# A change to a kernel

A Trainium2 kernel in raw Bass. Each change is traced through the code before it is run; then its result is given, and at the end why.

## The inputs

From the reference program:

~~~python
kernel_name = 'mk_macaron_d1_jaxref_r8_c379bd'
_drawn_inputs = setup_inputs
def setup_inputs(seed: int=0):
    np.random.seed(seed)
    _w = jnp.asarray
    def _L0_attn_setup():
        import jax, jax.numpy as jnp
        import numpy as np
        import math
        DIM = 128
        NUM_HEADS = 16
        HEAD_DIM = DIM // NUM_HEADS
        MAX_BIAS = 8.0
        SCALE = HEAD_DIM ** (-0.5)
        def _alibi_slopes(n):
            def pow2(n):
                start = 2.0 ** (-2.0 ** (-(math.log2(n) - 3)))
                return [start * start ** i for i in range(n)]
            if math.log2(n).is_integer():
                return pow2(n)
            c = 2 ** math.floor(math.log2(n))
            return pow2(c) + _alibi_slopes(2 * c)[0::2][:n - c]
        def _rotate_half(t):
            t1, t2 = jnp.split(t, 2, axis=-1)
            return jnp.concatenate([-t2, t1], axis=-1)
        key = jax.random.key(seed)
        k1, k2, k3, k4 = jax.random.split(key, 4)
        B, N, C = (2, 256, DIM)
        x = jax.random.normal(k1, (B, N, C), dtype=jnp.float32)
        qkv_w = jax.random.normal(k2, (3 * C, C), dtype=jnp.float32) * C ** (-0.5)
        proj_w = jax.random.normal(k3, (C, C), dtype=jnp.float32) * C ** (-0.5)
        proj_b = jax.random.normal(k4, (C,), dtype=jnp.float32) * 0.01
        slopes = jnp.asarray(np.array(_alibi_slopes(NUM_HEADS), dtype=np.float32))
        return {'x': x, 'qkv_w': qkv_w, 'proj_w': proj_w, 'proj_b': proj_b, 'slopes': slopes}
    _L0_attn_in = _L0_attn_setup()
    def _L0_ffn_setup():
        import jax, jax.numpy as jnp
        import numpy as np
        D = 128
        F = 352
        E = 8
        TOP_K = 2
        key = jax.random.key(seed)
        ks = jax.random.split(key, 6)
        std = 0.02
        x = jax.random.normal(ks[0], (2, 256, D), dtype=jnp.float32)
        router_w = jax.random.normal(ks[1], (D, E), dtype=jnp.float32) * std
        w1 = jax.random.normal(ks[2], (E, D, F), dtype=jnp.float32) * std
        v1 = jax.random.normal(ks[3], (E, D, F), dtype=jnp.float32) * std
        w2 = jax.random.normal(ks[4], (E, F, D), dtype=jnp.float32) * std
        bias = jnp.zeros((D,), dtype=jnp.float32)
        return {'x': x, 'router_w': router_w, 'w1': w1, 'v1': v1, 'w2': w2, 'bias': bias}
    _L0_ffn_in = _L0_ffn_setup()
    _d = {'L0_attn_x': _L0_attn_in['x'], 'L0_attn_qkv_w': _L0_attn_in['qkv_w'], 'L0_attn_proj_w': _L0_attn_in['proj_w'], 'L0_attn_proj_b': _L0_attn_in['proj_b'], 'L0_attn_slopes': _L0_attn_in['slopes'], 'L0_ffn_router_w': _L0_ffn_in['router_w'], 'L0_ffn_w1': _L0_ffn_in['w1'], 'L0_ffn_v1': _L0_ffn_in['v1'], 'L0_ffn_w2': _L0_ffn_in['w2'], 'L0_ffn_bias': _L0_ffn_in['bias']}
    _x0 = _d['L0_attn_x']
    _d['L0_attn_x'] = jax.random.normal(jax.random.fold_in(jax.random.key(seed), 1), (8, 256, 128), dtype=_x0.dtype)
    del _x0
    return _d
def setup_inputs(seed=0):
    import zlib
    import numpy as np
    out = dict(_drawn_inputs(seed))
    spreads = {'L0_ffn_bias': (0.0, 0.1)}
    factors = {'L0_attn_proj_b': 5.756,
     'L0_ffn_router_w': 8.0,
     'L0_ffn_w1': 8.0,
     'L0_ffn_v1': 8.0,
     'L0_ffn_w2': 8.0}
    for name, (base, spread) in spreads.items():
        noise = np.random.default_rng([zlib.crc32(name.encode()), seed]).standard_normal(out[name].shape)
        drawn = base * np.exp(spread * noise) if base else spread * noise
        out[name] = jnp.asarray(drawn.astype(out[name].dtype))
    for name, factor in factors.items():
        out[name] = (out[name] * factor).astype(out[name].dtype)
    return out
~~~

## The kernel

This version passes the check below. Parts that the changes do not touch are left out, as marked.

~~~python
from contextlib import ExitStack
import concourse.bass as bass
from concourse import mybir
F32 = mybir.dt.float32
F32R = mybir.dt.float32r
BF16 = mybir.dt.bfloat16
U32 = mybir.dt.uint32
I32 = mybir.dt.int32
ALU = mybir.AluOpType
ACT = mybir.ActivationFunctionType
AX = mybir.AxisListType
B, N, D = 8, 256, 128
P = 128
TB = N // P
NT = B * TB
# ... lines 16 to 29 left out
RUNS = [(0, FIRST[1]), (FIRST[1], sum(NB))]
# ... lines 31 to 37 left out
ZR = ZG + 1 + SPARE
SCRAP = 2 * B * N
YP_ROWS = SCRAP + P * ZR
PAIRS = [(0, 0), (1, 0), (2, 0), (0, 1), (1, 1), (0, 2)]
SPREAD = P // HD
FAR = len(PAIRS)
NEAR = 32
FARS = N // NEAR - 1
ROWS_LANDED = 16 * (4 * 3 + 1)
FV = N + NEAR * (FARS - 1)
FK = NEAR * (FARS - 1)
S2_ROWS = P
S1_ROWS = S2_ROWS - 2
VW = 32
RING = 3
CQ, CK, CV, CP, CR, CEND = 0, 128, 256, 384, 512, 520
GROUP_OF = [FIRST_G[p] + i // GS for p in range(3) for i in range(NB[p])]
SLOT = [GS * (FIRST_G[p] + i // GS) % XB + i % GS for p in range(3) for i in range(NB[p])]
LANDED = [16 * SLOT[:n + 1].count(SLOT[n]) for n in range(sum(NB))]
BEFORE = [max((m for m in range(n) if SLOT[m] == SLOT[n]), default=None) for n in range(sum(NB))]
GROUP = [[n for n in range(sum(NB)) if GROUP_OF[n] == g] for g in range(sum(NGS))]
# ... lines 59 to 73 stand in the diff
    first = [0] * 16 + [0, 1, 2, 4, 5, 6, 8, 9, 10, 12, 13, 14, 16]
    return range(first[n], first[n + 1]) if 16 <= n < 28 else range(0)
def near_parts(n):
    at = [2, 3, 4, 5, 9, 10, 11, 12, 16, 17, 18, 19, 20, 21, 22, 23]
    return [at.index(n)] if n in at else []
def macaron(nc, x, small_w, w1, v1, w2, ffn_bias, proj_b, slopes, ident, dist, dist_t, rope, expert_ids,
            far, ones_rows, out):
    ctx = ExitStack()
    with ctx:
        ctx.enter_context(nc.allow_low_precision(reason="exact splits"))
        def sb(name, shape, dt=F32):
            return ctx.enter_context(nc.sbuf_tensor(name, shape, dt))
        def sem(name):
            return ctx.enter_context(nc.semaphore(name))
        def sems(name, n):
            return [ctx.enter_context(nc.semaphore(f"{name}{i}")) for i in range(n)]
        xres = sb("xres", [P, NT, D])
        wu = sb("wu", [D, E, 4 * F], F32R)
        wd = sb("wd", [P, E, 3, D])
        wsm = sb("wsm", [D, CEND])
        ml = wd[96:96 + H, 0:2, 2, :].bitcast(BF16)
# ... lines 95 to 108 left out
        zero_rows1 = qk_f[:, 10224:10224 + ZR * XW].rearrange("p (z w) -> p z w", w=XW)
        xT1 = [qk_f[:, 512 * i:512 * i + 512] for i in range(2)]
        vaug = sb("vaug", [P, RING, TB, H, HD + 1])
        rope_sb = sb("rope_sb", [P, 2, N])
        idn, idn3 = sb("idn", [P, P]), sb("idn3", [P, P // NEAR * (P + NEAR)], BF16)
        xbT = sb("xbT", [P, 4, GS * P], F32R)
        xbT_hi, xbT_lo = [xbT[:, 0], xbT[:, 1]], [xbT[:, 2], xbT[:, 3]]
        xbT_flat = xbT[:, :, :].rearrange("p a n -> p (a n)")
        xd_hi, xd_lo = xbT_flat[:, 0:DT * P], xbT_flat[:, DT * P:2 * DT * P]
        lev = sb("lev", [P, 3, 2, N], BF16)
        far_l = lev[0:H, :, 0, :]
        xn2 = sb("xn2", [P, 2, TB, XW])
        scr = sb("scr", [P, 3336])
        def cut(a, n):
            return scr[:, a:a + n]
        xb = cut(0, XB * XW).rearrange("p (s d) -> p s d", s=XB)
        gel = cut(776, 2 * F).rearrange("p (s f) -> p s f", s=2)
        hid = cut(1480, 2 * F).rearrange("p (s f) -> p s f", s=2)
        hTs = cut(2184, 2 * 384).rearrange("p (s f) -> p s f", s=2)
        ysb = cut(2952, YS * P).rearrange("p (s d) -> p s d", s=YS)
        rc = cut(0, 2 * N).rearrange("p (s n) -> p s n", s=2)
# ... lines 130 to 135 stand in the diff
        xn2_again = cut(2816, 2 * TB * XW).rearrange("p (s t w) -> p s t w", s=2, t=TB)
        dgel = [cut(2312 + 512 * i, 512) for i in range(2)]
        dhid = [cut(776 + 512 * i, 512) for i in range(3)] + [vaug[:, :, :, :, :].rearrange("p r t h d -> p (r t h d)")[:, 0:512]]
        rc_e = stage[:, 2048:2560].rearrange("p (s n) -> p s n", s=2)
        rsn_e = stage[:, 2560:3072].rearrange("p (s n) -> p s n", s=2)
        xT_e = stage[:, 3072:3328]
        xnat_e = stage[:, 3328:3584].rearrange("p (t d) -> p t d", t=TB)
        late = stage[:, 0:NT * 2 * D].rearrange("p (b k t d) -> p b k t d", b=B, k=2, t=TB)
        dest = sb("dest", [P, sum(NB)], U32)
        oT_l = qk_f[:, 10240:10752]
        xT_l = qk_f[:, 10752:11008]
        att_l = qk_f[:, 11008:11264].rearrange("p (t d) -> p t d", t=TB)
        xn2_again_l = qk_f[:, 11264:11264 + 2 * TB * XW].rearrange("p (s t w) -> p s t w", s=2, t=TB)
        gd = stage[:, 5888:5888 + DT * E].rearrange("p (t e) -> p t e", t=DT)
        hbias, pbias = sb("hbias", [P, D]), sb("pbias", [P, D])
        tri, ones = sb("tri", [P, P], BF16), sb("ones", [P, P], BF16)
        slope8 = sb("slope8", [P, H])
        slope_col = sb("slope_col", [H, 1])
        ids = sb("ids", [P, 1, E])
        bst = sb("bst", [P, NT, 6])
        mv = sb("mv", [P, NT, 2])
# ... lines 157 to 167 left out
        run.append(qk_f[:, 7168:7168 + 2 * E].rearrange("p (i e) -> p i e", i=2))
# ... lines 169 to 196 left out
        bank = [ctx.enter_context(nc.psum_tensor(f"bank{i}", [P, 512], F32)) for i in range(8)]
# ... lines 198 to 200 left out
        psS1, psS2, psO, psD, psA = bank[5:7], bank[0:3], bank[3], bank[4], bank[7]
# ... lines 202 to 215 left out
        LNS = ("f1", "at", "f2")
# ... lines 217 to 223 left out
        xT_done = [sem(f"xT_done_{w}") for w in LNS]
# ... lines 225 to 238 left out
        v_full_at, v_copied, qk_full, cos_done, sin_done = (sem(n) for n in (
            "v_full_at", "v_copied", "qk_full", "cos_done", "sin_done"))
# ... lines 241 to 244 left out
        s2_full, exp_done, pv_full, oT_copied, o_full, rden_done, att_done = (sem(n) for n in (
            "s2_full", "exp_done", "pv_full", "oT_copied", "o_full", "rden_done", "att_done"))
# ... lines 247 to 251 left out
        def rt_at(r, c, step):
            per = 2 * CHUNKS[r][0] + 6
            return c * per - (3 if r == 0 and c else 0) + (per if step is None else step)
        def stored_count(s, last):
            return 16 * sum(1 for n in range(last + 1) if n % YS == s)
# ... lines 257 to 260 left out
        def loaded(engine, table, g, most):
            _, vals = nc.values_load_multi_w_load_instructions(
                table[0:1, g, :], engines=[engine], min_val=0, max_val=most,
                skip_runtime_bounds_check_because="the table's values are held in range by how it is made")
            return vals[0:GS]
        @block.sync
        def _(sp):
# ... lines 268 to 332 left out
            def late_rows(p, batches):
                for s in range(YS):
                    sp.wait_ge(y_stored[s], stored_count(s, FIRST[p] + NB[p] - 1))
                for b in batches:
                    sp.dma_start(late[:, b], pairs(p, b)).then_inc(late_landed[b], 16)
# ... lines 338 to 366 left out
                for dst, at, kind in ((ks[i], FAR, level), (qs[i], FAR, 6), (qs[i], FAR + 3, 3 + level), (ks[i], FAR + 3, 7)):
                    sp.dma_start(dst[at + level:at + level + SPREAD * (FARS - 1) + 1:SPREAD, :, :],
                                 bass.AP(d_far.tensor, kind * H * FV, [[NEAR, FARS], [FV, H], [1, N]])
                                 ).then_inc(stack_landed[i], 16)
            def pairs(r, b):
                return yp[r][b * 2 * N:(b + 1) * 2 * N, :].rearrange("(k t p) d -> p k t d", k=2, p=P)
            def stack_level(b, level, i):
                if level == 0 and i == 0 and b >= RING:
                    sp.wait_ge(s2_full, 16 * (b - RING + 1))
                if i == 0:
                    sp.wait_ge(split_step, b * 5 + (2, 4, 5)[level])
                for s, dst in ((0, qs[b % RING]), (1, ks[b % RING])):
                    t = [t for t, pair in enumerate(PAIRS) if pair[s] == level][i]
                    sp.dma_start(dst[t::SPREAD, :, :], lev[:, level, s, :]).then_inc(stack_landed[b % RING], 16)
            def grow_in(b):
                sp.wait_ge(comb[0], 4 * (b - 2))
                sp.dma_start(grow, pairs(0, b)).then_inc(g_landed, 16)
            blocks(0)
            for b in range(B):
                if b == 0:
# ... lines 387 to 404 stand in the diff
            results(range(SPLIT, B))
            sp.wait_ge(stored, B * 16)
        @block.gpsimd
        def _(pool):
            def rstd_of(w, c, first_tile, tiles):
                t = slice(first_tile, first_tile + tiles)
                pool.wait_ge(mean_done[w], (c + 1) * tiles)
                nc.gpsimd.tensor_scalar(rstd[:, t], mv[:, t, 1], EPS, None, ALU.add).then_inc(eps_done[w], 1)
                nc.gpsimd.tensor_scalar(nmr[:, t], mv[:, t, 0], -1.0, None, ALU.mult).then_inc(eps_done[w], 1)
                pool.wait_ge(eps_done[w], 2 * c + 2)
                nc.gpsimd.tensor_tensor(rstd[:, t], rstd[:, t], mhalf[:, 0:tiles], ALU.pow).then_inc(rstd_done[w], 1)
                pool.wait_ge(rstd_done[w], c + 1)
                nc.gpsimd.tensor_tensor(nmr[:, t], nmr[:, t], rstd[:, t], ALU.mult).then_inc(nmr_done[w], 1)
            def scatter(r, c, src, landed, tiles=None, places=(0, 1)):
                T = CHUNKS[r][0]
                p = 2 if r and c >= SPLIT else r
                pool.wait_ge(pos_done[r], c + r)
                pool.wait_ge(again_done[r], c + r)
                for t in tiles or range(c * T, (c + 1) * T):
                    for k in places:
# ... lines 425 to 443 left out
            def split_qk(b, step):
                r, rs_ = (rc_e, rsn_e) if b < 2 else (rc, rsn)
                if step == 0:
                    pool.wait_ge(cos_done, b + 1)
                    pool.wait_ge(sin_done, b * 2 + 2)
                    nc.gpsimd.tensor_tensor(r, r, rs_, ALU.add).then_inc(split_step, 1)
                elif step == 1:
                    pool.wait_ge(split_step, b * 5 + 2)
                    nc.gpsimd.tensor_tensor(r, r, lev[:, 0], ALU.subtract).then_inc(split_step, 1)
                else:
                    pool.wait_ge(split_step, b * 5 + 4)
                    nc.gpsimd.tensor_tensor(lev[:, 2], r, lev[:, 1], ALU.subtract).then_inc(split_step, 1)
# ... lines 456 to 468 left out
            def project_bias(b):
                pool.wait_ge(xn_done[1], 2 * b + 2)
                nc.gpsimd.tensor_tensor(xres[:, 2 * b:2 * b + 2, :], xres[:, 2 * b:2 * b + 2, :],
                                        pbias[:, None, :].broadcast_to([P, TB, D]), ALU.add).then_inc(pb_added, 1)
# ... lines 473 to 514 left out
            for c in range(4):
                rstd_of(0, c, 4 * c, 4)
# ... lines 517 to 544 left out
            rstd_of(1, 0, 0, TB)
            rstd_of(1, 1, 2, TB)
            for n in range(NB[0]):
                y_scatter(n)
                if n == 0:
                    project_bias(0)
                if n == 6:
                    split_qk(0, 0)
                if n == 9:
                    split_qk(0, 1)
                if n == 11:
                    split_qk(0, 2)
                if n == 8:
                    project_bias(1)
                if n == 14:
                    split_qk(1, 0)
                if n == 16:
                    split_qk(1, 1)
                if n == 18:
                    split_qk(1, 2)
            rstd_of(1, 2, 4, TB)
# ... lines 566 to 585 stand in the diff
                    pool.wait_ge(zmem, 7)
                    nc.gpsimd.iota(zero_rows2[:, :, D].bitcast(U32), [[1, ZG + 1]], base=SCRAP, channel_multiplier=ZR
                                   ).then_inc(numbered, 1)
                if b == B - 1:
                    pool.wait_ge(s2_full, 16 * (B - 1))
                    nc.gpsimd.iota(run[2][:, 0, :], [[REG, E]], base=0, channel_multiplier=0,
                                   allow_small_or_imprecise_dtypes=True).then_inc(numbered, 1)
                if b >= 1:
                    copy_again(b - 1)
            scatter2(B - 2)
            for n in range(FIRST[1], sum(NB)):
                y_scatter(n)
                i = n - FIRST[1]
                if i == 0:
                    number_pairs(B - 1)
                    rstd_of(2, B - 1, 2 * B - 2, TB)
                if i == 3:
                    copy_again(B - 1)
                if i in (8, 10, 12, 14):
                    scatter2(B - 1, [NT - 2 + (i - 8) // 4], [(i - 8) // 2 % 2])
                if i in (16, 18):
# ... lines 607 to 610 left out
        def _(act):
            copy, gelu, exp, ident_f = ACT.Copy, ACT.Gelu, ACT.Exp, ACT.Identity
            act.dma_start(wsm[:, :], small_w).then_inc(small_landed, 16)
# ... lines 614 to 618 left out
            def xT_copy(w, b, dst, src):
                act.wait_ge(xT_full[w], b + 1)
                nc.scalar.activation(dst, src, copy).then_inc(xT_done[w], 1)
# ... lines 622 to 666 left out
            def last_attention(i):
                if i == 1:
                    aT_copy(B - 1)
                if i == 4:
                    ln2(B - 1)
                if i == 5:
                    xT_copy(2, B - 1, xT_l, psD[:, 0:N])
            def ln2(b):
                if b >= 2:
                    act.wait_ge(scat2[b % 2], 64 * (b // 2))
                ln_apply(2, b, 2 * b, TB, lambda t: xn2[:, (t // TB) % 2, t % TB, 0:D])
            def between_blocks(n):
                for b, ln, lev0 in ((0, 2, 10), (1, 8, 17)):
                    if n == ln:
                        ln_at(b)
                    if n == ln + 1:
                        xT_copy(1, b, xT_e, psA[:, 0:N])
                    if n == ln + 2:
                        values(b)
# ... lines 686 to 698 left out
            def ln_at(b):
                if b:
                    act.wait_ge(xT_full[1], b)
                ln_apply(1, b, 2 * b, TB, lambda t: (xnat_e if b < 2 else xnat)[:, t % TB, :])
# ... lines 703 to 708 left out
            def values(b):
                act.wait_ge(v_full_at, b + 1)
                if b >= RING:
                    act.wait_ge(pv_full, 4 * (b - RING + 1))
                if b == 0:
                    act.wait_ge(vaug_done, 1)
                nc.scalar.activation(vaug[:, b % RING, :, :, 0:HD],
                                     psA[:, N:2 * N].rearrange("p (t h d) -> p t h d", t=TB, h=H), copy).then_inc(v_copied, 1)
# ... lines 717 to 738 left out
            def oT_copy(b, half):
                act.wait_ge(pv_full, 4 * b + 2 * half + 2)
                if b or half:
                    act.wait_ge(o_full, 2 * b + half)
                nc.scalar.activation(oT_l if last_of(b) else oT, psO[:, :], copy).then_inc(oT_copied, 1)
            def aT_copy(b):
                act.wait_ge(aT_full, b + 1)
                nc.scalar.activation(xT_l if last_of(b) else xT, psD[:, 0:N], copy).then_inc(aT_done, 1)
            ln_apply(0, 0, 0, DT, lambda t: xn0[:, t, :])
            up_high(0)
            xT_copy(0, 0, xT1[0], bank[7][:, :])
# ... lines 750 to 752 left out
            def xT_of(c):
                if c >= 2:
                    act.wait_ge(lg_full[0], c - 1)
                xT_copy(0, c, xT1[c % 2], bank[4][:, :])
            ln_of(1)
            gates(0, 0, slice(0, DT))
            for i in range(3 * E):
                dense_gelu(i)
                if i in UP_HIGH:
                    up_high(UP_HIGH.index(i) + 1)
                if i == 0:
                    xT_of(1)
                if i == 1:
                    ln_of(2)
                if i == 2:
                    act.wait_ge(idn_landed, 16)
                if i == 3:
                    xT_of(2)
                if i == 6:
                    ln_of(3)
                if i == 8:
                    xT_of(3)
            blocks(0)
            act.wait_ge(split_step, 10)
            act.wait_ge(near_step, 16)
            gates(0, 4, slice(DT, NT))
# ... lines 779 to 812 stand in the diff
            gates(1, 4, slice(SPLIT * TB, NT))
        @block.vector
        def _(dve):
            def ln_stats(w, first_tile, tiles):
                for t in range(first_tile, first_tile + tiles):
                    nc.vector.bn_stats(bst[:, t, :], xres[:, t, :]).then_inc(stats_done[w], 1)
                for t in range(first_tile, first_tile + tiles):
                    dve.wait_ge(stats_done[w], t + 1)
                    nc.vector.bn_aggr(mv[:, t, :], bst[:, t, :]).then_inc(mean_done[w], 1)
            def route_max(r, c, lg):
                T = CHUNKS[r][0]
                dve.wait_ge(lg_full[r], c + 1)
                for t in range(T):
                    nc.vector.max(top[:, c * T + t, :], lg[:, 8 * t:8 * t + 8]).then_inc(rt[r], 1)
            def route_index(r, c, lg):
                T = CHUNKS[r][0]
                for t in range(T):
                    dve.wait_ge(rt[r], rt_at(r, c, t + 1))
                    nc.vector.max_index(ix[:, t, :], top[:, c * T + t, :], lg[:, 8 * t:8 * t + 8]).then_inc(rt[r], 1)
            def route_top(r, c):
                T = CHUNKS[r][0]
# ... lines 834 to 858 left out
            def block_table(p, step):
                T, end, n = tables[p], run[p][:, END[p], :], GS * NGS[p]
                r, at, g = min(p, 1), 10 if p == 2 else 0, TAB_AT[FIRST_G[p]]
                if step == 0:
# ... lines 863 to 871 left out
                elif step == 1:
# ... lines 873 to 907 left out
            def gates(r, step, at, tiles):
                T = tiles.stop - tiles.start
                if step == 0:
# ... lines 911 to 960 left out
            def blocks(r):
# ... lines 962 to 965 left out
                for n in range(first, last + 1):
                    if n > first:
                        hT_copy(r, n - 1)
                        if r == 0:
                            for i in s1_early(n - 1):
                                row_max(0, i)
# ... lines 972 to 983 left out
                    else:
                        last_attention(n - first)
                        if 0 <= n - FIRST[2] - 7 < SPLIT:
                            combine(1, n - FIRST[2] - 7)
# ... lines 988 to 1008 left out
            def between_blocks(n):
# ... lines 1010 to 1038 left out
                for b, at in ((0, 6), (1, 13)):
                    if n == at:
                        rotate_cos(b)
                    if n in (at + 1, at + 2):
                        rotate_sin(b, n - at - 1)
# ... lines 1044 to 1047 left out
            def near_part(i, step):
                at = 8 * i
                if step < 3:
                    k = slice(NEAR * step, NEAR * step + NEAR)
                    if step == 0:
# ... lines 1053 to 1058 left out
                if step == 3:
                    dve.wait_ge(near_step, at + 3)
                    nc.vector.tensor_copy(near[i][0:96], near_t[0:96]).then_inc(near_step, 1)
                if step == 4:
                    dve.wait_ge(near_step, at + 4)
                    nc.vector.tensor_tensor(near_t[0:96], near_t[0:96], near[i][0:96], ALU.subtract).then_inc(near_step, 1)
                if step == 5:
                    dve.wait_ge(near_step, at + 5)
                    nc.vector.tensor_copy(near[i][32:64], near_t[32:64]).then_inc(near_step, 1)
                if step == 6:
                    nc.vector.tensor_copy(near_m[64:96], near_t[64:96]).then_inc(near_step, 1)
                if step == 7:
                    dve.wait_ge(near_step, at + 7)
                    nc.vector.tensor_tensor(near[i][64:96], near_t[64:96], near_m[64:96], ALU.subtract).then_inc(near_step, 1)
            def combine(r, b):
                at = 0 if r else 2
                if b == at:
                    dve.wait_ge(gate_step[r], 4 if r else 8)
                    dve.wait_ge(bias_added, 4 * r + 4)
                if r == 1:
                    if b == SPLIT:
                        dve.wait_ge(gate_step[1], 8)
                    dve.wait_ge(late_landed[b], 16)
                    rows = late[:, b]
                else:
                    dve.wait_ge(g_landed, 16 * (b - 1))
                    rows = grow
                for k in range(2):
                    for t in range(2 * b, 2 * b + 2):
                        if k:
                            dve.wait_ge(comb[r], 4 * (b - at) + t % 2 + 1)
                        nc.vector.scalar_tensor_tensor(xres[:, t, :], rows[:, k, t % 2, :], wts[r][:, t, k:k + 1], xres[:, t, :],
                                                       ALU.mult, ALU.add).then_inc(comb[r], 1)
            def rotate_cos(b):
                dve.wait_ge(qk_full, b + 1)
                if b == 0:
                    dve.wait_ge(rope_landed, 32)
                else:
                    dve.wait_ge(split_step, b * 5)
                nc.vector.tensor_tensor(rc_e if b < 2 else rc, psA[:, :].rearrange("p (s n) -> p s n", s=2),
                                        rope_sb[:, 0:1, :].broadcast_to([P, 2, N]), ALU.mult).then_inc(cos_done, 1)
            def rotate_sin(b, half):
                src, dst = slice(half * 64, half * 64 + 64), slice(64 - half * 64, 128 - half * 64)
                nc.vector.tensor_tensor((rsn_e if b < 2 else rsn)[dst], psA[src, :].rearrange("p (s n) -> p s n", s=2),
                                        rope_sb[src, 1:2, :].broadcast_to([64, 2, N]), ALU.mult).then_inc(sin_done, 1)
            def row_max(b, i):
                qt, hp = i // 8, i % 8
                dve.wait_ge(s1_full, b * 16 + i + 1)
                if i == 0 and b:
                    dve.wait_ge(mT_full, b)
                nc.vector.tensor_reduce(nm[:, qt, 2 * hp:2 * hp + 2], psS1[i % 2][:, :].rearrange("p (h n) -> p h n", h=2),
                                        AX.X, ALU.max, negate=True).then_inc(max_found, 1)
# ... lines 1111 to 1113 left out
            def normalize(b, half):
                dve.wait_ge(o_full, b * 2 + half + 1)
                nc.vector.reciprocal(rden[:, half], psD[:, :].rearrange("p (x v) -> p x v", v=VW)[:, :, HD:HD + 1]
                                     ).then_inc(rden_done, 1)
                dve.wait_ge(rden_done, b * 2 + half + 1)
                if b and half == 0:
                    dve.wait_ge(aT_full, b)
                for qt in range(TB):
                    to = att_l if last_of(b) else att
                    o = psD[:, :].rearrange("p (a q j v) -> p a q j v", a=2, q=TB, j=4)[:, :, qt, :, 0:HD]
                    r = rden[:, half].rearrange("p (a q j) o -> p a q j o", a=2, q=TB)[:, :, qt, :, :].broadcast_to([P, 2, 4, HD])
                    nc.vector.tensor_tensor(to[:, qt, half * 64:(half + 1) * 64].rearrange("p (a j d) -> p a j d", a=2, j=4),
# ... lines 1126 to 1140 left out
            dve.wait_ge(xT_done[0], 1)
# ... lines 1142 to 1149 left out
            for i in range(3 * E):
                dense_hid(i)
                if i in UP_LOW:
                    up_low(UP_LOW.index(i) + 1)
# ... lines 1154 to 1161 left out
                for c, again, index, hot, place in ((1, 2, 2, 3, 4), (2, 4, 5, 7, 8), (3, 8, 10, 11, 12)):
                    if i == again:
                        copy_again(c)
                    if i == index:
# ... lines 1166 to 1171 left out
                if i in (6, 9, 12, 15, 17, 20, 23):
                    dense_add((6, 9, 12, 15, 17, 20, 23).index(i))
                if i in (13, 16, 18):
                    block_table(0, (13, 16, 18).index(i))
                if i == 14:
                    zero_rows(0)
                if i == 21:
                    gates(0, 0, 4, slice(DT, NT))
            blocks(0)
            def combined_stats(b):
                dve.wait_ge(comb[0], 4 * (b - 2) + 4)
                ln_stats(1, 2 * b, TB)
            dve.wait_ge(y_copied, NB[0])
            nc.vector.memset(psO[:, :], 0.0).then_inc(pv_clean, 1)
            for b in range(B):
                for s in range(16):
                    if s == 2 and b >= 2:
                        route_pos(1, b - 2, rank2)
                    if s == 3 and b == B - 1:
                        zero_rows(1)
                    if 5 <= s < 8 and b == B - 1:
                        block_table(1, s - 5)
                    if s == 8 and b == B - 1:
                        gates(1, 0, 0, slice(0, SPLIT * TB))
                    if s == 9 and b >= 1:
                        attention_add(b - 1)
# ... lines 1198 to 1218 stand in the diff
                        normalize(b, 0)
                    if s == max_slot(b) and b + 1 < B:
                        max_low(b + 1)
                    if s == 12 and b == 0:
# ... lines 1223 to 1233 stand in the diff
                        route_top(1, b - 1)
            route_pos(1, B - 2, rank2)
            blocks(1)
            gates(1, 1, 4, slice(SPLIT * TB, NT))
            for b in range(SPLIT, B):
                combine(1, b)
        @block.tensor
        def _(pe):
            def logits(r, c, src, lg):
                T = CHUNKS[r][0]
                pe.wait_ge(xT_done[2 * r], c + 1)
                for t in range(T):
                    i = nc.tensor.matmul(lg[:, 8 * t:8 * t + 8], src[:, t * P:(t + 1) * P], wsm[:, CR:CEND], start=True, stop=True)
                i.then_inc(lg_full[r], 1)
            def ranks(r, c, rank):
                T = CHUNKS[r][0]
                if r == 0 and c == 1:
                    pe.wait_ge(tri_done, 1)
                    pe.wait_ge(pool_const, 13)
                pe.wait_ge(rt[r], rt_at(r, c, 2 * T + 3))
                nc.tensor.matmul(rank, tri[:, :], ohb[r][:, :, :], start=True, stop=False)
# ... lines 1255 to 1257 left out
            def dense_T(c):
                if c >= 2:
                    pe.wait_ge(xT_done[0], c)
# ... lines 1261 to 1351 left out
            def last_attention(i):
# ... lines 1353 to 1359 left out
                if i == 5:
                    ln_T(2, B - 1, lambda t: xn2[:, (B - 1) % 2, t, 0:D], psD)
                if i == 6:
                    logits(1, B - 1, xT_l, lg2)
                if i == 8:
                    ranks(1, B - 1, rank2)
            def between_blocks(n):
                for b, at in ((0, 3), (1, 9)):
                    if n == at:
                        if b:
                            pe.wait_ge(sin_done, 2 * b)
                        ln_T(1, b, lambda t: xnat_e[:, t, :], psA)
                    if n == at + 1:
                        value_mm(b)
                    if n == at + 2:
                        qk(b)
                for i in s1_early(n):
                    scores_1(0, i)
                if n == 29:
                    max_T(0)
            def ln_T(w, b, src, dst):
                pe.wait_ge(xn_done[w], 2 * b + 2)
                for t in range(TB):
# ... lines 1383 to 1397 stand in the diff
                if i == 0:
                    pe.wait_ge(stack_landed[b % RING], ROWS_LANDED + (b // RING + 1) * 16 * 2 * len(PAIRS))
                    if b:
                        pe.wait_ge(ml_done, b)
                if i == 0 and b == 0:
                    pe.wait_ge(near_step, 8)
                    pe.wait_ge(idn3_done, 3)
                if i >= 2:
                    pe.wait_ge(max_found, b * 16 + i - 1)
                o = psS1[i % 2]
                for j in range(2):
                    h = 2 * hp + j
                    nc.tensor.matmul(o[:, j * N:(j + 1) * N], qs[b % RING][0:S1_ROWS, h, qt * P:(qt + 1) * P],
                                     ks[b % RING][0:S1_ROWS, h, :], start=(j == 0), stop=False)
                add_near(o, 0, qt, hp).then_inc(s1_full, 1)
            def add_near(o, i, tile, hp):
                o = o[:, :].rearrange("p (h n) -> p h n", h=2)
                for x in range(P // NEAR):
                    at = tile * P + x * NEAR
                    m = nc.tensor.matmul(o[:, :, at:at + NEAR], idn3[:, x * P:(x + 1) * P], near[i][:, 2 * hp:2 * hp + 2, :],
                                         start=False, stop=(x == P // NEAR - 1))
# ... lines 1419 to 1451 left out
            def out_T(b, half):
                pe.wait_ge(oT_copied, b * 2 + half + 1)
                if half == 0 and b:
                    pe.wait_ge(x2_done, b)
                if half == 1:
# ... lines 1457 to 1465 left out
            def project(b):
                pe.wait_ge(aT_done, b + 1)
                for t in range(TB):
                    m = nc.tensor.matmul(psD[:, N + t * P:N + (t + 1) * P], (xT_l if last_of(b) else xT)[:, t * P:(t + 1) * P],
                                         wsm[:, CP:CP + P], start=True, stop=True)
# ... lines 1471 to 1473 left out
            pe.wait_ge(small_landed, 16)
            logits(0, 0, xT1[0], routing_bank(0)[0])
            pe.wait_ge(xd_step, 2)
            for i in range(3 * E):
                dense_up(i)
                for c, turn, rank in ((1, 0, 4), (2, 3, 8), (3, 8, 12)):
                    if i == turn:
                        dense_T(c)
                    if i == turn + 1:
                        if c >= 2:
                            pe.wait_ge(rt[0], rt_at(0, c - 2, 2 * DT if c == 2 else 2 * DT + 5))
                        logits(0, c, xT1[c % 2], routing_bank(c)[0])
                    if i == rank:
                        ranks(0, c, routing_bank(c)[1])
                if i == 2:
                    pe.wait_ge(down_landed, 48)
                if i >= 2:
                    dense_down(i - 2)
            blocks(0)
            for b in range(B):
# ... lines 1494 to 1512 stand in the diff
                        out_T(b - 1, 1)
                    if s in (5, 9, 13):
                        weighted_values(b, s // 4 - 1)
                    if s == 6 and b >= 1:
                        att_T(b - 1)
                    if s == 8 and b >= 1:
                        project(b - 1)
                    if s == 11:
                        out_T(b, 0)
                    if s == max_slot(b) and b + 1 < B:
                        max_T(b + 1)
                    if s == 13 and b >= 1:
                        pe.wait_ge(att_done, 4 * b + 2)
                        ln_T(2, b - 1, lambda t: xn2[:, (b - 1) % 2, t, 0:D], psD)
                    if s == 15 and b >= 1:
                        logits(1, b - 1, xT, lg2)
            weighted_values(B - 1, 3)
            ranks(1, B - 2, rank2)
            blocks(1)
def _constants():
# ... lines 1533 to 1549 left out
def kernel(L0_attn_x, L0_attn_qkv_w, L0_attn_proj_w, L0_attn_proj_b, L0_attn_slopes, L0_ffn_router_w, L0_ffn_w1,
# ... lines 1551 to 1564 left out
    arrays = {"in_" + n: np.ascontiguousarray(a) for n, a in arrays.items()}
    nc = bacc.Bacc("TRN2", target_bir_lowering=False, num_devices=1)
    args = [nc.dram_tensor(n, a.shape, mybir.dt.from_np(a.dtype), kind="ExternalInput").ap() for n, a in arrays.items()]
# ... lines 1568 to 1570 left out
~~~

## The check

Each version is built for the chip and then run in the instruction-level simulator with its race detector on. The run must end, and the outputs must be finite and agree with the reference within bounds. A version can fail by a data race, a semaphore race, a deadlock, NaN or inf, wrong values, a read of memory that it has not written, or a refusal by the build. The simulator fills memory that was never written with NaN and refuses most reads of bytes that still belong to an earlier tile.

## Change 1, to the kernel above

~~~diff
--- before.py
+++ after.py
@@ -59,15 +59,28 @@
 NEXT = {GROUP[g][min(1, len(GROUP[g]) - 1)]: g + 1 for g in range(sum(NGS) - 1) if g + 1 != FIRST_G[1]}
 CHUNKS = [(4, 4), (2, 8)]
 ROUTED = [CHUNKS[0][1], SPLIT, CHUNKS[1][1]]
-S1_SLOTS = [1, 2, 1, 2, 1, 1, 1, 2, 2, 1, 1, 1, 0, 0, 0, 0]
-S1_LATE = [0, 0, 0, 0, 0, 1, 2, 2, 2, 2, 2, 2, 2, 1, 0, 0]
+S1_SLOTS = [1, 1, 2, 2, 0, 1, 1, 2, 2, 2, 1, 1, 0, 0, 0, 0]
+S1_LATE = [0, 0, 0, 0, 1, 1, 2, 2, 2, 2, 2, 2, 2, 0, 0, 0]
+S1_THIRD = [1, 2, 1, 2, 1, 2, 1, 2, 2, 1, 1, 0, 0, 0, 0, 0]
+S1_REST = [1, 2, 1, 1, 1, 2, 1, 2, 2, 0, 1, 0, 0, 0, 0, 0]
+S1_AHEAD = [13, 14]
 def s1_units(b, s):
-    slots = S1_LATE if b == 1 else S1_SLOTS
-    return range(sum(slots[:s]), sum(slots[:s + 1]))
+    slots = (S1_SLOTS, S1_LATE, S1_THIRD)[b] if b < 3 else S1_REST
+    units = []
+    if b + 1 < B:
+        at = 0 if b < 3 else len(S1_AHEAD)
+        units = [(b + 1, at + i) for i in range(sum(slots[:s]), sum(slots[:s + 1]))]
+    if b >= 2 and b + 2 < B and s in S1_AHEAD:
+        units.append((b + 2, S1_AHEAD.index(s)))
+    return units
 def max_slot(b):
-    return 14 if b == 1 else 12
-def shift(b):
-    return 8 if b == 0 else 0
+    return (12, 13)[b] if b < 2 else 11
+PROJECT = {2: (0, 8), 3: (1, 0)}
+for late in range(4, B):
+    PROJECT[late] = (late - 3, 10)
+def after(b, s, slots, of=range(B)):
+    n = 16 * b + s - slots
+    return [x for x in of if PROJECT.get(x) == (n // 16, n % 16)]
 UP_HIGH = [0, 2, 5, 7, 11, 14, 17]
 UP_LOW = [1, 3, 7, 9, 13, 16, 19]
 def s1_early(n):
@@ -130,6 +143,7 @@
         rsn = cut(512, 2 * N).rearrange("p (s n) -> p s n", s=2)
         oT = cut(1024, 512)
         xT = cut(1536, N)
+        xT_p = sb("xT_p", [P, N])[:, :]
         att = cut(1792, N).rearrange("p (t d) -> p t d", t=TB)
         xnat = cut(2048, N).rearrange("p (t d) -> p t d", t=TB)
         grow = cut(2304, 2 * TB * D).rearrange("p (k t d) -> p k t d", k=2, t=TB)
@@ -387,18 +401,17 @@
                     sp.dma_start(grow, pairs(0, 2)).then_inc(g_landed, 16)
                     for level in range(3):
                         far_in(2, level)
-                if b == 0:
                     grow_in(3)
-                if b == 1:
-                    grow_in(4)
-                if b >= 2 and b + 4 < B:
-                    grow_in(b + 4)
                 if b + 2 < B:
                     for level in range(3):
                         if b == 1 and level == 2:
                             grow_in(5)
                         for i in range(3 - level):
                             stack_level(b + 2, level, i)
+                if b == 0:
+                    grow_in(4)
+                if b in (1, 2):
+                    grow_in(b + 5)
             blocks(1)
             results(range(SPLIT))
             late_rows(2, range(SPLIT, B))
@@ -566,20 +579,23 @@
             def scatter2(b, tiles=None, places=(0, 1)):
                 scatter(1, b, lambda t, k: xn2_twice(t // TB, k)[:, t % TB, :], scat2[b % 2], tiles, places)
             for b in range(B):
+                if b < 2:
+                    project_bias(b + 2)
+                    rstd_of(1, b + 3, 2 * b + 6, TB)
                 if b + 2 < B:
-                    project_bias(b + 2)
+                    for step in range(3):
+                        split_qk(b + 2, step)
                 if b >= 2:
                     scatter2(b - 2)
                 if b == B - 1:
                     zero_scatter(1)
-                if b + 3 < B:
-                    rstd_of(1, b + 3, 2 * b + 6, TB)
-                if b + 2 < B:
-                    for step in range(3):
-                        split_qk(b + 2, step)
+                if b >= 1 and b + 3 < B:
+                    project_bias(b + 3)
                 if b >= 1:
                     number_pairs(b - 1)
                     rstd_of(2, b - 1, 2 * b - 2, TB)
+                if b >= 1 and b + 4 < B:
+                    rstd_of(1, b + 4, 2 * b + 8, TB)
                 if b == B - 2:
                     pool.wait_ge(s2_full, 16 * (B - 2))
                     nc.gpsimd.memset(zero_rows2, 0.0).then_inc(zmem, 1)
@@ -779,34 +795,34 @@
             for b in range(B):
                 for s in range(16):
                     attention_exp(b, s)
-                    if s == shift(b) and b + 2 < B:
-                        xT_copy(1, b + 2, xT, psA[:, 0:N])
-                    if s == 1 + shift(b) and b + 2 < B:
-                        values(b + 2)
+                    for x in after(b, s, 0):
+                        xT_copy(1, x, xT_p, psA[:, 0:N])
+                    for x in after(b, s, 5, range(4)) + after(b, s, 9, range(4, B)):
+                        values(x)
                     if s == 2 and b >= 1:
                         oT_copy(b - 1, 1)
                     if s == 7 and b == 0:
                         ln_at(2)
                     if s == 13 and b == 0:
                         ln_at(3)
-                    if s == (6 if b else 13) and b + 2 < B:
+                    if s == (13, 6, 0)[min(b, 2)] and b + 2 < B:
                         part(b + 2, 0)
                     if s == 7 and b >= 1:
                         aT_copy(b - 1)
-                    if s == (8 if b else 15) and b + 2 < B:
+                    if s == (15, 8, 2)[min(b, 2)] and b + 2 < B:
                         part(b + 2, 1)
                     if s == 10:
                         oT_copy(b, 0)
-                        if b >= 1:
-                            ln2(b - 1)
+                    if s == 8 and b >= 1 and b + 3 < B:
+                        ln_at(b + 3)
+                    if s == 11 and b >= 1:
+                        ln2(b - 1)
                     if s == max_slot(b) and b + 1 < B:
                         max_high(b + 1)
                         max_row(b + 1, 0)
                         max_row(b + 1, 1)
                     if s == 13 and b >= 1:
                         xT_copy(2, b - 1, xT, psD[:, 0:N])
-                    if s == 14 and b >= 1 and b + 3 < B:
-                        ln_at(b + 3)
             oT_copy(B - 1, 1)
             gates(1, 0, slice(0, SPLIT * TB))
             blocks(1)
@@ -1198,21 +1214,21 @@
                         dve.wait_ge(x2_done, b)
                         ln_stats(2, 2 * b - 2, TB)
                     if b + 1 < B:
-                        for i in s1_units(b, s):
-                            row_max(b + 1, i)
+                        for x, i in s1_units(b, s):
+                            row_max(x, i)
                     if s == 4 and b >= 1:
                         normalize(b - 1, 1)
-                    if s == (4 if b else 11) and b + 2 < B:
-                        rotate_cos(b + 2)
+                    for x in after(b, s, 3, [2]) + after(b, s, 4, [3]) + after(b, s, 2, range(4, B)):
+                        rotate_cos(x)
                     for half in range(2):
-                        if s == (5 + half if b else 11) and b + 2 < B:
-                            rotate_sin(b + 2, half)
+                        for x in after(b, s, 3, [2]) + after(b, s, 4, [3]) + after(b, s, 3 + half, range(4, B)):
+                            rotate_sin(x, half)
                     if s == 1 and b == 0:
                         gates(0, 1, 4, slice(DT, NT))
-                    if s == 3 and b < 2:
-                        combine(0, 2 * b + 2)
-                    if s == 4 and b < 2:
-                        combined_stats(2 * b + 2)
+                    if s == 3 and b < 4:
+                        combine(0, (2, 4, 6, 7)[b])
+                    if s == (4 if b < 2 else 6) and b < 4:
+                        combined_stats((2, 4, 6, 7)[b])
                     if s == 9 and b == 0:
                         combine(0, 3)
                     if s == 11 and b >= 1:
@@ -1223,11 +1239,10 @@
                         normalize(b, 0)
                     if s == 10 and b == 0:
                         combined_stats(3)
-                    if b >= 1 and b + 4 < B:
-                        if s == (14 if b == 1 else 13):
-                            combine(0, b + 4)
-                        if s == (15 if b == 1 else 14):
-                            combined_stats(b + 4)
+                    if s == 14 and b == 1:
+                        combine(0, 5)
+                    if s == 15 and b == 1:
+                        combined_stats(5)
                     if s == 15 and b >= 1:
                         route_max(1, b - 1, lg2)
                         route_index(1, b - 1, lg2)
@@ -1383,15 +1398,21 @@
                     i = nc.tensor.transpose(dst[:, t * P:(t + 1) * P], src(t), idn[:, :])
                 i.then_inc(xT_full[w], 1)
             def value_mm(b):
-                pe.wait_ge(xT_done[1], b + 1)
+                if b < 2:
+                    pe.wait_ge(xT_done[1], b + 1)
+                else:
+                    pe.wait_ge(sin_done, 2 * b + 2)
                 for t in range(TB):
-                    i = nc.tensor.matmul(psA[:, N + t * P:N + (t + 1) * P], (xT_e if b < 2 else xT)[:, t * P:(t + 1) * P],
+                    i = nc.tensor.matmul(psA[:, N + t * P:N + (t + 1) * P], (xT_e if b < 2 else xT_p)[:, t * P:(t + 1) * P],
                                          wsm[:, CV:CV + P], start=True, stop=True)
                 i.then_inc(v_full_at, 1)
             def qk(b):
-                pe.wait_ge(v_copied, b + 1)
+                if b < 2:
+                    pe.wait_ge(v_copied, b + 1)
+                else:
+                    pe.wait_ge(xT_done[1], b + 1)
                 for s in range(2):
-                    i = nc.tensor.matmul(psA[:, s * N:(s + 1) * N], wsm[:, s * P:(s + 1) * P], xT_e if b < 2 else xT, start=True, stop=True)
+                    i = nc.tensor.matmul(psA[:, s * N:(s + 1) * N], wsm[:, s * P:(s + 1) * P], xT_e if b < 2 else xT_p, start=True, stop=True)
                 i.then_inc(qk_full, 1)
             def scores_1(b, i):
                 qt, hp = i // 8, i % 8
@@ -1494,19 +1515,20 @@
                 for s in range(16):
                     scores_2(b, s)
                     if b + 1 < B:
-                        for i in s1_units(b, s):
-                            scores_1(b + 1, i)
-                    if s == shift(b) and b + 2 < B:
-                        pe.wait_ge(sin_done, 2 * b + 4)
-                        ln_T(1, b + 2, lambda t: xnat[:, t, :], psA)
+                        for x, i in s1_units(b, s):
+                            scores_1(x, i)
+                    for x in after(b, s, 0):
+                        pe.wait_ge(sin_done, 2 * x)
+                        pe.wait_ge(v_copied, x)
+                        ln_T(1, x, lambda t: xnat[:, t, :], psA)
                     if s == 1 and b >= 2:
                         ranks(1, b - 2, rank2)
                     if s == 1 and b >= 1:
                         weighted_values(b - 1, 3)
-                    if s == 1 + shift(b) and b + 2 < B:
-                        value_mm(b + 2)
-                    if s == 2 + shift(b) and b + 2 < B:
-                        qk(b + 2)
+                    for x in after(b, s, 5, range(4)) + after(b, s, 8, range(4, B)):
+                        value_mm(x)
+                    for x in after(b, s, 1):
+                        qk(x)
                     if s == 3 and b >= 1:
                         if b >= 2:
                             pe.wait_ge(rt[1], rt_at(1, b - 1, 0))
~~~

### Trace

1. Hunks in order.
- Schedule tables: `S1_SLOTS`, `S1_LATE`, new `S1_THIRD`, `S1_REST`, `S1_AHEAD`. `s1_units` yields (batch, unit) pairs. `max_slot` becomes 12, 13, 11. `shift` gives way to `PROJECT`/`after`.
- New SBUF tensor `xT_p`, 256 fp32 per partition (1 KiB).
- SP: `grow_in(4)`, `(6)`, `(7)` go behind the stack levels.
- Pool: order of `project_bias`, `rstd_of(1, …)`, `split_qk`, `scatter2`.
- ACT: slots of `xT_copy`, `values`, `part`, `ln_at`, `ln2`; psA, xT_p, lev, xnat.
- DVE: `row_max` pairs, `rotate_*`, `combine`, `combined_stats`.
- PE: `value_mm` and `qk` change order and waits for b >= 2; psA is bank 7.
- PE loop: slots of `ln_T`, `value_mm`, `qk`; a new `v_copied` wait.

2. Do the tables cover each unit once? `S1_SLOTS`: 1+1+2+2+0+1+1+2+2+2+1+1 = 16. `S1_LATE`: 1+1+7·2 = 16. `S1_THIRD`: 1+2+1+2+1+2+1+2+2+1+1 = 16. `S1_REST`: 1+2+1+1+1+2+1+2+2+0+1 = 14, starting at unit 2. At b=2, slots 13 and 14 issue (4,0) and (4,1); b=3 issues (4,2) to (4,15). At b=5 the ahead units are (7,0) and (7,1), and b=6 finishes batch 7. The last filled slots are 11, 12, 10, 10 against `max_slot` 12, 13, 11, 11, so each `max_T` follows its units in program order. PE and DVE call the same function, so the order agrees.

3. Can an ahead unit overwrite live maxima? `row_max(4,0)` writes nm[:, 0, 0:2] at b=2 slot 13. Its line `dve.wait_ge(mT_full, b)` needs 4, the transpose of batch 3, issued at slot 11. `scores_1(4,0)` has `pe.wait_ge(ml_done, b)`, also 4, which belongs to `max_low(3)` at slot 11. Unit 2 at b=3 waits `max_found` 65, given by `row_max(4,0)`. The bodies of `max_T` and `max_low` are left out; the printed waits carry the right counts.

4. Are the stacked rows of batch 4 there at b=2 slot 13? `scores_1` waits `stack_landed[1]` at 208+2·192. SP's `stack_level(4, …)` waits `s2_full` 32, which batch 1's second scores reach, so ring slot 1 is free. It then waits `split_step` 22, 24, 25. ACT's parts of batch 4 are at b=2 slots 0 and 2, and Pool's `split_qk(4)` opens iteration 2. All precede slot 13. For batch 7 the wait is `s2_full` 80, met when batch 4 ends, before b=5 slot 13.

5. psA with `qk` before `value_mm`. Batch 2, PROJECT (0,8): `ln_T` at slot 8 waits `sin_done` 4 and `v_copied` 2. `xT_copy` fills xT_p. `qk` at slot 9 waits `xT_done[1]` 3 and overwrites both halves. DVE rotates at slot 11. `value_mm` at slot 13 waits `sin_done` 6, and `values` copies at slot 13 after `v_full_at` 3. Can `qk` destroy values not yet copied? Its `v_copied` wait is gone, but `ln_T` holds `pe.wait_ge(v_copied, x)` ahead of it on the same queue. Can `value_mm` meet `rotate_cos`, which also reads psA? `rotate_cos` precedes both `rotate_sin` on DVE, whose queue the Trainium skill (PSUM page) states to be strict FIFO; the second sine's count closes it. The same waits keep two engines off the bank.

6. Later trips. Batch 3, (1,0): `ln_T` at b=1 slot 0 waits `sin_done` 6 and `v_copied` 3, both from b=0. `qk` is at slot 1, rotation at 4, `value_mm` and `values` at 5. `values(3)` needs `pv_full` 4, from `weighted_values(0, 3)` at b=1 slot 1. Batch 4, (1,10): `qk` slot 11, cosine 12, sines 13 and 14, `value_mm` b=2 slot 2, `values` slot 3 with `pv_full` 8 from slot 1. Batch 7, (4,10): `values` at b=5 slot 3 needs `pv_full` 20, from b=5 slot 1. No cycle.

7. Who writes xT_p, and can it be overwritten early? The only writer is `xT_copy(1, x, xT_p, …)`, first at b=0 slot 8, before `qk(2)` reads it past `xT_done[1]` 3. The next write waits `xT_full[1]` 4, raised by `ln_T(3)`, which stands behind `value_mm(2)`, and `v_copied` 3 proves that matmul complete. The old `xT` now serves only `aT_copy` and the second norm. The operand shape equals the old one.

8. xnat: `ln_at(4)` at b=1 slot 8 waits `xT_full[1]` 4, from `ln_T(3)` at b=1 slot 0. It also needs the batch 4 rstd: Pool's `rstd_of(1, 4, …)` waits `mean_done[1]` 10, from `combined_stats(4)` at b=1 slot 4. `ln_T(4)` at slot 10 follows.

9. grow. `combine` order is 2, 3 (b=0), 4, 5 (b=1), 6, 7. Load order is 2, 3, 4, 5, 6, 7. `grow_in(4)` waits `comb` 8; `grow_in(5)`, before level 2 of stack 3, waits 12 from b=1 slot 3; `grow_in(6)` waits 16 from b=1 slot 14; `grow_in(7)` waits 20 from b=2 slot 3. Could `combine(0,5)` at slot 14 block the SP it needs? SP needs `split_step` 17 and 19, and ACT's parts of batch 3 are at b=1 slots 6 and 8. The b=1 chain closes.

10. Deadlock through Pool. Iteration 1: `project_bias(3)`, `rstd_of(1,4)`, `split_qk(3)`, `project_bias(4)` (xn_done 10, ACT b=1 slot 8), `number_pairs(0)`, `rstd_of(2,0)`, `rstd_of(1,5)` (mean 12, DVE b=1 slot 15), `copy_again(0)`. ACT's `part(4,0)` at b=2 slot 0 needs `split_qk(4)` step 0 after those. None of the printed waits needs ACT beyond b=1. In iteration 2, `scatter2(0)` needs `route_pos(1,0)` at DVE b=2 slot 2, and it now follows the split, so ACT's slots 0 and 2 are not held by it. `ln2(1)` at slot 11 needs `rstd_of(2,1)`, behind `project_bias(5)`, which needs ACT slot 8. Iterations 3 to 5 repeat with `PROJECT` one batch later. The calls of `rstd_of(1, c)` still run c=0..7, so `eps_done` thresholds hold.

11. rc, rsn and lev. `rotate_cos(4)` at b=1 slot 12 waits `split_step` 20, all five steps of batch 3. `rotate_cos(5)` at b=2 slot 12 waits 25, with the parts at slots 0 and 2. lev reuse depends on the wait inside `part`, which is left out. Stack 3 is released by b=1 events, so such a wait at b=2 slot 0 can be met.

12. Python details. `after` returns lists, so the additions are legal. `for x in after(…)` makes `x` local to the ACT, DVE and PE bodies. A load of the input `x` inside one of those bodies would then fail. ACT's first lines after `wsm` are left out; the printed lines show no such use. The SBUF total cannot be formed; the growth is 1 KiB.

13. The riskiest access is `qk` writing all of bank 7 without its own `v_copied` wait, closed by `pe.wait_ge(v_copied, x)` before `ln_T`. Next is the ahead unit, closed by `ml_done` and `mT_full`. No printed line gives a fault, so the forecast is a pass, with the unseen body of `part` and the name `x` as the remaining doubts.

Verdict before the run: it passes the check (chance of passing: 77 in 100).

### Result

The version passed the check. It also gave the right result on a Trainium2 chip.

## Why change 1 passed

A near version failed with a data race:

~~~text
PsumBankConflict: PSUM bank conflict (core 0): Activation READ(bank7) and the earlier PE WRITE(bank7) both use PSUM bank 7, partitions 0-31, and nothing orders them: the earlier instruction is PE instruction #1337 and engine Activation is only synchronized with PE instructions through #1323.
Prior Instruction I-8845 :  PE Matmult out=[dt.float32@bank7_set+384:[[512, 128], [1, 128]]] in=[dt.float32@wsm_set+256:[[520, 128], [1, 128]], dt.float32@xT_p_set+128:[[256, 128], [1, 128]]] start_tensor_calc=True stop_tensor_calc=True tile_size=(128, 128) tile_position=(0, 0)  update:S[v_full_at]++1
[cut]
~~~

From that version to this one:

~~~diff
--- before.py
+++ after.py
@@ -79,9 +79,7 @@
 for late in range(4, B):
     PROJECT[late] = (late - 3, 10)
-def after(b, s, slots):
+def after(b, s, slots, of=range(B)):
     n = 16 * b + s - slots
-    return [x for x, at in PROJECT.items() if at == (n // 16, n % 16)]
-def x_late(b, s):
-    return b >= 2 and s < 8
+    return [x for x in of if PROJECT.get(x) == (n // 16, n % 16)]
 UP_HIGH = [0, 2, 5, 7, 11, 14, 17]
 UP_LOW = [1, 3, 7, 9, 13, 16, 19]
@@ -800,5 +798,5 @@
                     for x in after(b, s, 0):
                         xT_copy(1, x, xT_p, psA[:, 0:N])
-                    for x in after(b, s, 9 if x_late(b, s) else 5):
+                    for x in after(b, s, 5, range(4)) + after(b, s, 9, range(4, B)):
                         values(x)
                     if s == 2 and b >= 1:
@@ -1221,8 +1219,8 @@
                     if s == 4 and b >= 1:
                         normalize(b - 1, 1)
-                    for x in after(b, s, 3 if b == 0 else 4 if b == 1 and s < 8 else 2):
+                    for x in after(b, s, 3, [2]) + after(b, s, 4, [3]) + after(b, s, 2, range(4, B)):
                         rotate_cos(x)
                     for half in range(2):
-                        for x in after(b, s, 3 if b == 0 else 4 if b == 1 and s < 8 else 3 + half):
+                        for x in after(b, s, 3, [2]) + after(b, s, 4, [3]) + after(b, s, 3 + half, range(4, B)):
                             rotate_sin(x, half)
                     if s == 1 and b == 0:
@@ -1528,5 +1526,5 @@
                     if s == 1 and b >= 1:
                         weighted_values(b - 1, 3)
-                    for x in after(b, s, 8 if x_late(b, s) else 5):
+                    for x in after(b, s, 5, range(4)) + after(b, s, 8, range(4, B)):
                         value_mm(x)
                     for x in after(b, s, 1):
~~~

The easiest place to break is bank 7. `values(x)` reads it, and its only wait on `value_mm` is `act.wait_ge(v_full_at, b + 1)`, a running count. That count means batch x only if each batch's `value_mm` is issued exactly once.

The passing lines secure this: `after(b, s, 5, range(4)) + after(b, s, 8, range(4, B))` on PE and the matching 5 and 9 on ACT. The batch picks its delay, so each x matches one slot.

The near version chose by slot, with `8 if x_late(b, s) else 5`. Batch 4, at (1, 10), then matched twice: (1, 15) with delay 5 and (2, 2) with delay 8. `values(4)` likewise fell at (1, 15) and (2, 3). The first `value_mm(4)` already brought `v_full_at` to 5, which is all of `v_full_at` that either `values(4)` waits for. The second product could still be writing the bank.

The message fits: PE #1337 writes `bank7_set+384` from `xT_p_set+128` with `update:S[v_full_at]++1`, while ACT is synchronised only through #1323. It names neither the batch nor which `values` call; batch 4 is likely, as the first batch doubled. The rule against two engines in one bank and quadrant is on the Trainium skill's PSUM page; the missing order is the message's.

The dropped `v_copied` wait in `qk` is covered by `pe.wait_ge(v_copied, x)` before `ln_T`.

The trace in hindsight. The forecast was right. Steps 5 and 6 decided it: they place `value_mm(4)` at b=2 slot 2 and `values(4)` at slot 3, and tie `values` to `v_full_at`. They never ask whether a batch could match two slots, the near version's fault, and step 13 ranks `qk` highest instead.

Step 10 is false in "Iterations 3 to 5 repeat": `b + 3 < B` ends `project_bias` at b=4 and `b + 4 < B` ends `rstd_of(1, …)` at b=3, so iteration 5 has neither. The conclusion stands.

The result settles the doubts about `part` (step 11) and the local name `x` (step 12). Steps 3 and 11 rested partly on the left-out bodies of `max_T`, `max_low` and `part`, and step 6 on the left-out `pv_full` increments.

To carry over. When a schedule is rewritten as a lookup with a delay, check that each batch matches exactly one slot on every engine, because a repeated producer lets a wait on a running count be met before the second write is done.
